# A change to a kernel

A Trainium2 kernel in raw Bass. Each change is traced through the code before it is run; then its result is given, and at the end why.

## The kernel

This version passes the check below. Parts that the changes do not touch are left out, as marked.

~~~python
from contextlib import ExitStack
import concourse.bass as bass
from concourse import mybir
F32 = mybir.dt.float32
F32R = mybir.dt.float32r
ALU = mybir.AluOpType
ACT = mybir.ActivationFunctionType
P = 128
HEAD = 32
HPG = P // HEAD
WINDOW = 64
KEYS = P + 2 * WINDOW
EPS = 1e-5
NEG = -3.0e38
DMA = 16
def bass_xattn_ffn(nc, x, ctx_rows, ctx_t, w_proj, b_proj, w_gates, u_gates, biases, w_out, u_out, b_out, in_c,
                   out, x1_dram, x2t_dram):
    B, T, D = x.shape
    TT = T // P
    G = D // P
    SCALE = float(HEAD) ** -0.5
    NG = 3
    UNITS = NG * G
    TILES = B * TT
    SLOTS = TILES * G
    ALL_UNITS = B * UNITS
    KSTEPS = 2 * G
    KEY0 = [max(P * t - WINDOW, 0) for t in range(TT)]
    SEEN = [min(P * (t + 1) + WINDOW, T) - KEY0[t] for t in range(TT)]
    MASK0 = [WINDOW + KEY0[t] - (P * t - WINDOW) for t in range(TT)]
    MASKW = KEYS + 2 * WINDOW
    OWN0 = [P * t - KEY0[t] for t in range(TT)]
    BLK = 32
    SIDES = []
    for t in range(TT):
        blocks = [(0, 0, 0), (0, 1, BLK), (1, 1, BLK)] if t > 0 else []
        if t < TT - 1:
            right = OWN0[t] + P
            blocks += [(2, 2, right), (3, 2, right), (3, 3, right + BLK)]
        SIDES.append(blocks)
    SIDE_Q = [slice(WINDOW if t == 0 else 0, WINDOW if t == TT - 1 else P) for t in range(TT)]
    FIRST_CELL = G * TT + 3
    OWN_BANKS = FIRST_CELL + 1
    WHOLE = OWN_BANKS // G
    XR = 4
    PAIR = 2
    chunks = [(gt, u, k) for gt in range(NG) for u in (1, 0) for k in range(0, G, PAIR)]
    NCH = len(chunks)
    cell_order = [(u, k) for u in range(2) for k in range(G)]
    cell_order += [(u, G + k) for u in range(2) for k in range(G)]
    cell_order += [(u, k) for u in range(2, UNITS - 1) for k in range(KSTEPS)]
# ... lines 52 to 57 left out
    PER_SLOT = [len(o) // (TT * G) for o in orders]
    def v_loads(i):
        if G * i >= OWN_BANKS:
            return 1 + (i % TT > 0) + (i % TT < TT - 1)
        return 2
    steps = []
# ... lines 64 to 67 left out
    late = []
    def cells(n):
        nonlocal cells_done
        for b, j in products[cells_done:cells_done + n]:
            u, _ = orders[b][j]
            steps.append(("cell", (b, j)))
            if j == last_of[b][u]:
                steps.append(("gate", UNITS * b + u))
                gates_due.append(("blend", UNITS * b + u))
                if u == UNITS - 1 or (b == 0 and u % NG == NG - 1):
                    last_renewal.append(("state", G * b + u // NG))
            if b > 0 and j == state_read:
                renewals.extend(("state", G * b + m) for m in range(G - 1))
        cells_done += min(n, len(products) - cells_done)
    def gates():
        due = gates_due + late
        late[:] = last_renewal
        steps.extend(due)
        gates_due.clear()
        last_renewal.clear()
    def renew():
        steps.extend(renewals)
        renewals.clear()
    def tile_steps(kind, i):
        if 0 <= i < TILES:
            steps.append((kind, i))
# ... lines 94 to 97 left out
    SPLIT_AT = {1: [0], 2: [1], G: [2, 3], 2 * G: [4, 5, 6], 3 * G: [7, 8, 9], 4 * G: [10, 11]}
    LOAD_AT = {0: [0, 1, 2], 1: [3], G - 1: [4], G: [5], G + 2: [6], G + 3: [7], 2 * G + 2: [8], 2 * G + 3: [9],
               3 * G: [10], 3 * G + 1: [11]}
    STATE_CHUNKS = [max(c for c in range(NCH) if chunks[c][:2] == (gt, 1)) for gt in range(NG)]
    row_at = {G + 1: 0, 3 * G + 1: 1, 4 * G + 1: 2}
    n = 0
    while cells_done < len(products):
        i, s = n // G, n % G
        steps.extend(("load_w", c) for c in LOAD_AT.get(n, []))
        early = n <= FIRST_CELL
        if s == 1 and early:
            tile_steps("resid", i - 1)
        if n - 1 in row_at:
            steps.append(("column", row_at[n - 1]))
        if n < SLOTS:
            steps.append(("turn", n))
        if s == 1 and early:
            tile_steps("stat2", i - 1)
            steps.extend(("rest", c) for c in SPLIT_AT.get(n - 1, [])[1:2])
        if s == 3 and early:
            tile_steps("ln1", i + 2)
# ... lines 119 to 122 left out
                tile_steps((None, "query", "turn2", "spread")[s], (None, i + 1, i - 1, i)[s])
# ... lines 124 to 127 left out
            tile_steps("ln2b", i - 1)
        if s == 3 and not early:
            tile_steps("mult", i)
        if early:
            tile_steps(("proj", "query", "turn2", "spread")[s], (i - 1, i + 1, i - 1, i)[s])
# ... lines 133 to 135 left out
            tile_steps("query_out", i + 1)
# ... lines 137 to 147 left out
        if s == 0:
            tile_steps("ln1b", i + 1)
            steps.extend(("rest", c) for c in SPLIT_AT.get(n, [])[0:1])
            tile_steps("bias", i + 1)
            if not early:
                tile_steps("proj", i - 1)
                tile_steps("resid", i - 1)
                tile_steps("stat2", i - 1)
            tile_steps("load_k", i + 2)
            tile_steps("load_v", i + 1) if i > 0 else None
        if s == 2:
            tile_steps("load_x", i + 3)
            if not early:
                tile_steps("ln1", i + 2)
        if s == 3 and early:
            tile_steps("mult", i)
        if s == 3 and i >= WHOLE:
            tile_steps("halves", i)
        if FIRST_CELL <= n < FIRST_CELL + 2:
            steps.append(("split_proj", PAIR * (n - FIRST_CELL)))
        steps.extend(("split", c) for c in SPLIT_AT.get(n, []))
        if 0 < n < G:
            steps.extend(("rest", c) for c in SPLIT_AT.get(n, []))
        if n == 0:
            steps.append(("half_bias", 0))
            steps.append(("halve_c0", 0))
        if n >= FIRST_CELL:
            cells(PER_SLOT[min((n - FIRST_CELL) // (TT * G), B - 1)] - 2)
# ... lines 176 to 182 left out
    RING = 8
# ... lines 184 to 190 left out
    H_RING = 6
    with ExitStack() as ctx:
        def sb(name, shape, dt):
            return ctx.enter_context(nc.sbuf_tensor(name, shape, dt))
        def pb(name):
            return ctx.enter_context(nc.psum_tensor(name, [P, 512], F32))
        def sem(name):
            return ctx.enter_context(nc.semaphore(name))
        gate_w = sb("gate_w", [P, NG, 2, 2, G, D], F32R)
        state = sb("state", [P, G, T], F32)
        with nc.sbuf_tensor("early_w", [P, 2 * G, D], F32) as early_w:
            raw_w = [early_w[:, k:k + PAIR, :] for k in range(0, 2 * G, PAIR)]
        RAW = len(raw_w)
        x2t_odd = sb("x2t_odd", [P, 2, G, T], F32R)
        x2t_even = sb("x2t_even", [P, 2, G, T], F32R)
        x2t = [x2t_even, x2t_odd]
# ... lines 207 to 214 left out
        queries = sb("queries", [P, G, P], F32)
        keys = sb("keys", [P, 2, G, KEYS], F32)
        values = sb("values", [P, 2, 2, D], F32)
        probs = sb("probs", [P, 2, HPG, KEYS], F32)
        probs_t = sb("probs_t", [P, 2 * HPG, P], F32)
        recip = sb("recip", [P, G, P], F32)
# ... lines 221 to 226 left out
        ident = sb("ident", [P, P], F32)
# ... lines 228 to 231 left out
        bias = sb("bias", [P, NG, G], F32)
# ... lines 233 to 243 left out
        ps_a = [pb(f"ps_a{h}") for h in range(HPG)]
        ps_v = pb("ps_v")
        ps_m = pb("ps_m")
        ps_g = [pb("ps_g0"), pb("ps_g1")]
        x_in = [sem(f"x_in{r}") for r in range(XR)]
        k_in = [sem("k_in0"), sem("k_in1")]
# ... lines 250 to 262 left out
        masked = sem("masked"); inverted = sem("inverted"); turned_b = sem("turned_b"); cleared = sem("cleared")
        attn_t = sem("attn_t"); x1_done = sem("x1_done")
        stat2 = sem("stat2"); aggr2 = sem("aggr2"); var2 = sem("var2"); x2_done = sem("x2_done"); x2_lo = sem("x2_lo")
# ... lines 266 to 269 left out
        q_ready = sem("q_ready"); expd = sem("expd"); turned_a = sem("turned_a"); recip_out = sem("recip_out")
        attn_round = sem("attn_round"); wp_hi = sem("wp_hi")
        x2_hi = sem("x2_hi"); w_hi = sem("w_hi"); gated = sem("gated"); c_hi = sem("c_hi")
        c0_hi = sem("c0_hi"); out_hi = sem("out_hi"); tanhed = sem("tanhed")
        q_turned = sem("q_turned"); scored = sem("scored"); turned = sem("turned"); turned_2 = sem("turned_2"); valued = sem("valued")
        spread = sem("spread"); projected = sem("projected"); state_used = sem("state_used")
# ... lines 276 to 285 left out
        x1_ring += [raw_wo[:, k, :] for k in range(G)] + [raw_uo[:, k, :] for k in range(G)]
        h_ring = [probs_t[:, HPG * r:HPG * (r + 1), :].rearrange("p a q -> p (a q)") for r in range(2)]
        h_ring += [xr[:, r, :] for r in range(XR)]
        x2t_home = {B - 1: x2t[(B - 1) % 2], B - 2: x2t[B % 2]}
        for r, b in enumerate(range(B - 3, 1, -1)):
            x2t_home[b] = gate_w[:, 1 + r // 2, r % 2]
        x2t_home[1] = x2t_home[B - 1]
        x2t_home[0] = x2t_home[B - 2]
        ps_turn = [ps_g[0] if n < OWN_BANKS else ps_a[0] for n in range(SLOTS)]
        ps_ring = ps_a + [ps_v, ps_m] + ps_g
        block = ctx.enter_context(nc.Block())
        def need(eng, s, n):
            if n > 0:
                eng.wait_ge(s, n)
        @block.sync
        def _(sp):
# ... lines 302 to 305 left out
            def load_x1(first, last):
                for o in range(first, last):
                    b, t = outs[o]
                    sp.dma_start(x1_ring[o % X1_RING], x1_rows[TT * b + t]).then_inc(x1_in[o % X1_RING], DMA)
            for kind, i in steps:
                b, t = (i // TT, i % TT) if isinstance(i, int) else (0, 0)
                if kind == "load_x":
                    need(sp, x1_out[i % XR], DMA * (i // XR))
                    need(sp, x2_done, i - XR + 1)
                    sp.dma_start(xr[:, i % XR, :], x_rows[i]).then_inc(x_in[i % XR], DMA)
                if kind == "load_k":
                    need(sp, scored, G * (i - 1))
                    sp.dma_start(keys[:, i % 2, :, 0:SEEN[t]], k_cols[b, :, :, KEY0[t]:KEY0[t] + SEEN[t]])\
                      .then_inc(k_in[i % 2], DMA)
                if kind == "load_v":
                    need(sp, valued, G * (i - 1))
                    own = P * t if G * i >= OWN_BANKS else KEY0[t]
                    sp.dma_start(values[:, i % 2, 0], ctx_rows[b, own:own + P, :]).then_inc(v_in[i % 2], DMA)
                    if G * i < OWN_BANKS:
                        sp.dma_start(values[0:SEEN[t] - P, i % 2, 1], ctx_rows[b, own + P:own + SEEN[t], :])\
                          .then_inc(v_in[i % 2], DMA)
                    if G * i >= OWN_BANKS and t > 0:
                        sp.dma_start(values[0:WINDOW, i % 2, 1], ctx_rows[b, own - WINDOW:own, :])\
                          .then_inc(v_in[i % 2], DMA)
# ... lines 330 to 334 left out
                if kind == "load_w":
                    gt, u, k = chunks[i]
                    rows = (u_gates if u else w_gates)[gt][k * P:(k + PAIR) * P, :]
                    need(sp, w_lo, PAIR * (i - RAW + 1))
                    sp.dma_start(raw_w[i % RAW], rows.rearrange("(k p) n -> p k n", p=P)).then_inc(w_in[i], DMA)
                if kind == "ln2b":
                    sp.wait_ge(x1_done, i + 1)
                    sp.dma_start(x1_rows[i], xr[:, i % XR, :]).then_inc(x1_out[i % XR], DMA)
                if kind == "turn2" and b < B - 2:
                    sp.wait_ge(x2_lo, i + 1)
                    sp.dma_start(x2t_dram[b, :, :, :, t * P:(t + 1) * P],
                                 x2t[b % 2][:, :, :, t * P:(t + 1) * P].bitcast(F32)).then_inc(x2t_out[b % 2], DMA)
                if kind == "load_out":
                    sp.wait_ge(scored, SLOTS)
                    sp.wait_ge(valued, SLOTS)
                    sp.dma_start(raw_wo, w_out.rearrange("(k p) n -> p k n", p=P)).then_inc(raw_in, DMA)
                    sp.dma_start(raw_uo, u_out.rearrange("(k p) n -> p k n", p=P)).then_inc(raw_in, DMA)
                    sp.wait_ge(xr_ready, TILES)
                    sp.dma_start(bp_row[:, :], b_out.partition_broadcast(P)).then_inc(bo_in, DMA)
                    sp.wait_ge(turned, SLOTS)
                    sp.wait_ge(turned_b, SLOTS)
                    for r in range(XR):
                        sp.wait_ge(x1_out[r], DMA * (TILES // XR))
                    load_x1(0, 4)
            def reload(b):
                for part in range(2):
                    sp.dma_start(x2t_home[b][:, part].bitcast(F32), x2t_dram[b, :, part]).then_inc(x2t_in[b], DMA)
# ... lines 362 to 391 left out
        def _(pool):
            pool.memset(ident[:, :], 0.0).then_inc(consts, 1)
            pool.memset(mask[:, :], 0.0).then_inc(consts, 1)
            pool.memset(half[:, :], -0.5).then_inc(consts, 1)
# ... lines 396 to 403 left out
            for kind, i in steps:
# ... lines 405 to 408 left out
                if kind == "bias":
                    pool.wait_ge(ln1, i + 1)
                    if i == 0:
                        pool.wait_ge(bp_in, DMA)
# ... lines 413 to 445 left out
        def _(pe):
            def product(ps, lhs, rhs, start, stop):
                pe.matmul(ps, lhs[0], rhs[0], start=start, stop=False)
                pe.matmul(ps, lhs[0], rhs[1], start=False, stop=False)
                return pe.matmul(ps, lhs[1], rhs[0], start=False, stop=stop)
            pe.wait_ge(consts, 4)
            for kind, i in steps:
                if kind == "query":
                    pe.wait_ge(ln1, i + 1)
                    need(pe, q_ready, i)
                    need(pe, x1_done, i - 1)
                    for g in range(G):
                        mm = pe.transpose(ps_m[:, g * P:(g + 1) * P], xn[:, g * P:(g + 1) * P], ident[:, :])
                    mm.then_inc(q_turned, 1)
                if kind == "score":
                    tile, g = i // G, i % G
                    if g == 0:
                        pe.wait_ge(k_in[tile % 2], DMA * (tile // 2 + 1))
                        pe.wait_ge(q_ready, tile + 1)
                    need(pe, masked, HPG * i)
                    if i - 2 >= OWN_BANKS:
                        pe.wait_ge(turned_a, i - 1)
                    seen = SEEN[tile % TT]
                    for h in range(HPG):
                        rows = slice(HEAD * h, HEAD * (h + 1))
                        mm = pe.matmul(ps_a[h][:, 0:seen], queries[rows, g, :], keys[rows, tile % 2, g, 0:seen],
                                       start=True, stop=True)
                    mm.then_inc(scored, 1)
                if kind == "turn":
                    own = OWN0[i // G % TT]
                    if i < OWN_BANKS:
                        need(pe, turned_a, i)
                        need(pe, turned_b, i)
                        for c in range(2):
                            some = min(SEEN[i // G % TT] - c * P, P)
                            for h in range(HPG):
                                pe.wait_ge(expd, HPG * i + h + 1)
                                mm = pe.transpose(ps_g[c][0:some, h * P:(h + 1) * P],
                                                  probs[:, i % 2, h, c * P:c * P + some], ident[:, :])
                            mm.then_inc((turned, turned_2)[c], 1)
                        continue
                    pe.wait_ge(masked, min(HPG * (i + 1) + 1, HPG * SLOTS))
                    for h in range(HPG):
                        pe.wait_ge(expd, HPG * i + h + 1)
                        mm = pe.transpose(ps_turn[i][:, h * P:(h + 1) * P], probs[:, i % 2, h, own:own + P], ident[:, :])
                    mm.then_inc(turned, 1)
                if kind == "value":
                    tile, g = i // G, i % G
                    pe.wait_ge(turned_a, i + 1)
                    pe.wait_ge(turned_b, i + 1)
                    if g == 0:
                        pe.wait_ge(v_in[tile % 2], DMA * sum(v_loads(j) for j in range(tile % 2, tile + 1, 2)))
                        need(pe, attn_t, tile)
                    if i < OWN_BANKS:
                        for c in range(2):
                            some = min(SEEN[tile % TT] - c * P, P)
                            for h in range(HPG):
                                d = slice(g * P + HEAD * h, g * P + HEAD * (h + 1))
                                mm = pe.matmul(ps_v[HEAD * h:HEAD * (h + 1), g * P:(g + 1) * P],
                                               values[0:some, tile % 2, c, d], probs_t[0:some, HPG * c + h, :],
                                               start=(c == 0), stop=(c == 1))
                        mm.then_inc(valued, 1)
                        continue
                    for h in range(HPG):
                        d = slice(g * P + HEAD * h, g * P + HEAD * (h + 1))
                        pe.matmul(ps_v[HEAD * h:HEAD * (h + 1), g * P:(g + 1) * P], values[:, tile % 2, 0, d],
                                  probs_t[:, h, :], start=True, stop=False)
                    side = SIDE_Q[tile % TT]
                    for h in range(HPG):
                        d = slice(g * P + HEAD * h, g * P + HEAD * (h + 1))
                        mm = pe.matmul(ps_v[HEAD * h:HEAD * (h + 1), g * P + side.start:g * P + side.stop],
                                       values[:, tile % 2, 1, d], probs_t[:, HPG + h, side],
                                       start=False, stop=True)
                    mm.then_inc(valued, 1)
                if kind == "row":
                    pe.wait_ge(c0_lo, 1)
                    pe.wait_ge(w_lo, PAIR * (STATE_CHUNKS[i] + 1))
                    pe.wait_ge(q_ready, min(n for n in row_at if row_at[n] == i) // G + 2)
                    for k in range(G):
                        for part in range(2):
                            mm = pe.matmul(ps_m[0:HEAD, :], c0_cols[:, k, :], gate_w[:, i, 1, part, k, :],
                                           start=(k == 0 and part == 0), stop=(k == G - 1 and part == 1))
                    mm.then_inc(row_done, 1)
                if kind == "spread":
                    pe.wait_ge(inv, G * (i + 1))
                    need(pe, q_ready, min(i + 2, TILES))
                    need(pe, x2_lo, i)
                    for g in range(G):
                        mm = pe.transpose(ps_m[:, g * P:(g + 1) * P], recip[:, g, :], ident[:, :])
                    mm.then_inc(spread, 1)
                if kind == "proj":
                    if i == 0:
                        pe.wait_ge(wp_in, DMA)
                    if i < WHOLE:
                        pe.wait_ge(attn_t, i + 1)
                        for k in range(G):
                            mm = pe.matmul(ps_m[:, :], attn[:, k, :], wp[:, k, :], start=(k == 0), stop=(k == G - 1))
                    else:
                        pe.wait_ge(wp_lo, G)
                        pe.wait_ge(attn_split, i - WHOLE + 1)
                        for k in range(G):
                            mm = product(ps_m[:, :], (attn_hi[:, k, :], attn_lo[:, k, :]),
                                         (proj_w[:, 0, k, :], proj_w[:, 1, k, :]), k == 0, k == G - 1)
                    mm.then_inc(projected, 1)
                if kind == "turn2":
                    pe.wait_ge(x2_done, i + 1)
                    need(pe, q_ready, min(i + 3, TILES))
                    need(pe, column_turned, len([n for n in row_at if n < G * (i + 1) + 2]))
                    for k in range(G):
                        mm = pe.transpose(ps_m[:, k * P:(k + 1) * P], x2[:, k * P:(k + 1) * P], ident[:, :])
                    mm.then_inc(x2_turned, 1)
                if kind == "cell":
                    b, j = i
                    u, part = orders[b][j]
                    m, gt, k = u // NG, u % NG, part % G
                    if j == 0:
                        pe.wait_ge(w_lo, PAIR * NCH)
                        pe.wait_ge(turned_a, OWN_BANKS)
                        pe.wait_ge(turned_b, OWN_BANKS)
                        pe.wait_ge(x2_lo, TT * (b + 1))
                    if j == first_of[b][u]:
                        need(pe, gated, UNITS * b + u - 1)
# ... lines 568 to 575 left out
                    if j == last_of[b][u]:
                        mm.then_inc(gate_sum, 1)
                    if b > 0 and j == state_read:
                        mm.then_inc(state_used, 1)
            for j, (b, t) in enumerate(items):
                ps = ps_ring[j % RING]
# ... lines 582 to 593 left out
                for k in range(G):
# ... lines 595 to 597 left out
                    else:
                        mm = product(ps[:, :], (x2t_home[b][:, 0, k, cols], x2t_home[b][:, 1, k, cols]),
                                     (wo_hi[:, k, :], wo_lo[:, k, :]), k == 0, k == G - 1)
                mm.then_inc(out_sum, 1)
        @block.scalar
        def _(act):
            act.dma_start(c0[:, :], in_c).then_inc(c_in, DMA)
            act.dma_start(bp_row[:, :], b_proj.partition_broadcast(P)).then_inc(bp_in, DMA)
            for gt in range(NG):
                act.dma_start(bias[:, gt, :], biases[gt]).then_inc(const_in, DMA)
            for kind, i in steps:
                if kind == "query_out":
                    act.wait_ge(q_turned, i + 1)
                    need(act, scored, G * i)
                    act.activation(queries[:, :, :], ps_m[:, :].rearrange("p (g q) -> p g q", g=G), ACT.Copy)\
                       .then_inc(q_ready, 1)
                if kind == "halve_c0":
                    act.wait_ge(c_in, DMA)
                    act.wait_ge(c0_zero, 1)
                    act.activation(c0_cols[:, :, 0], c0[:, :], ACT.Copy).then_inc(c0_hi, 1)
                if kind == "exp":
                    need(act, inverted, i - 2 * G + 1)
                    for h in range(HPG):
                        act.wait_ge(masked, HPG * i + h + 1)
                        row = probs[:, i % 2, h, 0:SEEN[i // G % TT]]
                        act.activation(row, row, ACT.Exp, bias=rowmin[:, i % 2, h:h + 1], scale=-1.0,
                                       accum_out=rowsum[:, i // G % 2, i % G, h:h + 1]).then_inc(expd, 1)
                if kind == "turn":
                    act.wait_ge(turned, i + 1)
                    need(act, valued, i)
                    act.activation(probs_t[:, 0:HPG, :], ps_turn[i][:, :].rearrange("p (a q) -> p a q", a=HPG), ACT.Copy)\
                       .then_inc(turned_a, 1)
                if kind == "spread":
                    act.wait_ge(spread, i + 1)
                    act.activation(attn, ps_m[:, :].rearrange("p (g q) -> p g q", g=G), ACT.Copy).then_inc(recip_out, 1)
                if kind == "halves":
                    act.wait_ge(attn_t, i + 1)
                    need(act, projected, i)
                    act.activation(attn_hi[:, :, :], attn, ACT.Copy).then_inc(attn_round, 1)
                if kind == "split_proj":
                    if i == 0:
                        act.wait_ge(wp_in, DMA)
                    for k in range(i, i + PAIR):
                        act.activation(proj_w[:, 0, k, :], wp[:, k, :], ACT.Copy).then_inc(wp_hi, 1)
                if kind == "turn2":
                    b, t = i // TT, i % TT
                    act.wait_ge(x2_turned, i + 1)
                    if t == 0 and b >= 2:
                        act.wait_ge(gate_sum, UNITS * (b - 1))
                        act.wait_ge(x2t_out[b % 2], DMA * TT * (b // 2))
                    act.activation(x2t[b % 2][:, 0, :, t * P:(t + 1) * P], ps_m[:, :].rearrange("p (k q) -> p k q", k=G),
                                   ACT.Copy).then_inc(x2_hi, 1)
                if kind == "split":
                    gt, u, k0 = chunks[i]
                    act.wait_ge(w_in[i], DMA)
                    for k in range(k0, k0 + PAIR):
                        act.activation(gate_w[:, gt, u, 0, k, :], raw_w[i % RAW][:, k - k0, :], ACT.Copy)\
                           .then_inc(w_hi, 1)
                if kind == "gate":
# ... lines 657 to 664 left out
                    act.activation(gate[:, min(gt, 1), :], ps_g[i % 2][:, :], ACT.Tanh,
                                   bias=(first_bias if b == 0 else bias)[:, gt, m:m + 1],
                                   scale=1.0 if gt == 0 else 0.5).then_inc(gated, 1)
                    if i == ALL_UNITS - 3:
                        act.wait_ge(raw_in, 2 * DMA)
                        for k in range(2 * G):
                            hi, raw = (wo_hi, raw_wo) if k < G else (uo_hi, raw_uo)
                            act.activation(hi[:, k % G, :], raw[:, k % G, :], ACT.Copy).then_inc(out_hi, 1)
                if kind == "state":
                    b, m = i // G, i % G
                    need(act, state_used, b)
                    act.wait_ge(cell, i + 1)
                    act.activation(state_hi[:, m, :], state[:, m, :], ACT.Copy, scale=0.5).then_inc(c_hi, 1)
            for o in range(len(outs)):
                row = h_ring[o % H_RING]
# ... lines 680 to 682 left out
        def _(dve):
            dve.wait_ge(consts, 6)
            for kind, i in steps:
# ... lines 686 to 694 left out
                if kind == "ln1b":
# ... lines 696 to 698 left out
                    if i - 2 < WHOLE:
                        need(dve, projected, i - 1)
                    else:
                        dve.wait_ge(attn_split, i - 1 - WHOLE)
                    dve.tensor_scalar(xn[:, :], xr[:, i % XR, :], mv1[:, r, 0:1], rs1[:, r:r + 1],
                                      ALU.subtract, ALU.mult).then_inc(ln1, 1)
                if kind == "score":
                    t = i // G % TT
                    dve.wait_ge(scored, i + 1)
                    need(dve, expd, HPG * (i - 1))
                    if i - 2 >= OWN_BANKS:
                        dve.wait_ge(turned_b, i - 1)
                    for h in range(HPG):
                        dve.tensor_tensor_reduce(probs[:, i % 2, h, 0:SEEN[t]], ps_a[h][:, 0:SEEN[t]],
                                                 mask[:, MASK0[t]:MASK0[t] + SEEN[t]], -SCALE, -NEG, ALU.add, ALU.min,
                                                 rowmin[:, i % 2, h:h + 1]).then_inc(masked, 1)
                if kind == "recip":
                    r, g = i // G % 2, i % G
                    dve.wait_ge(expd, HPG * (i + 1))
                    need(dve, inv, i - 2 * G + 1)
                    dve.reciprocal(invsum[:, r, g, :], rowsum[:, r, g, :]).then_inc(inverted, 1)
                if kind == "turn" and i < OWN_BANKS:
                    some = min(SEEN[i // G % TT] - P, P)
                    dve.wait_ge(turned_2, i + 1)
                    need(dve, valued, i)
                    dve.tensor_copy(probs_t[0:some, HPG:2 * HPG, :],
                                    ps_g[1][0:some, :].rearrange("p (a q) -> p a q", a=HPG)).then_inc(turned_b, 1)
                if kind == "sides":
                    dve.wait_ge(expd, HPG * (i + 1))
                    need(dve, valued, i)
                    if i == OWN_BANKS:
                        dve.memset(probs_t[:, HPG:2 * HPG, :], 0.0).then_inc(cleared, 1)
                        dve.wait_ge(cleared, 1)
                    for queries_of, keys_of, col in SIDES[i // G % TT]:
                        q = slice(BLK * queries_of, BLK * (queries_of + 1))
                        turn = dve.transpose(probs_t[BLK * keys_of:BLK * (keys_of + 1), HPG:2 * HPG, q],
                                             probs[q, i % 2, :, col:col + BLK])
                    turn.then_inc(turned_b, 1)
                if kind == "mult":
                    dve.wait_ge(recip_out, i + 1)
                    dve.wait_ge(valued, G * (i + 1))
                    dve.tensor_tensor(tile_row[:, :], ps_v[:, :], tile_row[:, :], ALU.mult).then_inc(attn_t, 1)
                if kind == "resid":
                    row = xr[:, i % XR, :]
                    dve.wait_ge(projected, i + 1)
                    dve.wait_ge(xr_ready, i + 1)
                    dve.tensor_tensor(row, ps_m[:, :], row, ALU.add).then_inc(x1_done, 1)
                if kind == "stat2":
                    r = i % 2
                    row = xr[:, i % XR, :]
                    dve.wait_ge(x1_done, i + 1)
                    dve.bn_stats(st2[:, r, :], row).then_inc(stat2, 1)
                    dve.wait_ge(stat2, i + 1)
                    dve.bn_aggr(mv2[:, r, :], st2[:, r, :]).then_inc(aggr2, 1)
                    dve.wait_ge(aggr2, i + 1)
                    need(dve, rstd2, i - 1)
                    dve.tensor_scalar(ve2[:, r:r + 1], mv2[:, r, 1:2], EPS, None, ALU.add).then_inc(var2, 1)
                if kind == "ln2b":
                    r = i % 2
                    dve.wait_ge(rstd2, i + 1)
                    dve.wait_ge(q_turned, min(i + 3, TILES))
                    dve.tensor_scalar(x2[:, :], xr[:, i % XR, :], mv2[:, r, 0:1], rs2[:, r:r + 1],
                                      ALU.subtract, ALU.mult).then_inc(x2_done, 1)
                if kind == "turn2":
                    b, t = i // TT, i % TT
                    cols = slice(t * P, (t + 1) * P)
                    dve.wait_ge(x2_hi, i + 1)
                    dve.tensor_tensor(x2t[b % 2][:, 1, :, cols], ps_m[:, :].rearrange("p (k q) -> p k q", k=G),
                                      x2t[b % 2][:, 0, :, cols].bitcast(F32), ALU.subtract).then_inc(x2_lo, 1)
                if kind == "halve_c0":
                    dve.memset(c0_cols[:, :, :].bitcast(F32), 0.0).then_inc(c0_zero, 1)
                    dve.wait_ge(c0_hi, 1)
                    dve.tensor_tensor(c0_cols[:, :, 1], c0[:, :], c0_cols[:, :, 0].bitcast(F32), ALU.subtract)\
                       .then_inc(c0_lo, 1)
                if kind == "column":
# ... lines 774 to 776 left out
                    for a in range(0, P, BLK):
                        row_part = ps_m[0:BLK, :].rearrange("p (m j) -> p m j", j=P)[:, :, a:a + BLK]
                        turn = dve.transpose(column_t[a:a + BLK, :, :], row_part)
                    turn.then_inc(column_turned, 1)
                    dve.wait_ge(column_turned, i + 1)
                    scale = 0.5 if i else 1.0
                    dve.scalar_tensor_tensor(out=first_bias[:, i, :], in0=column_t[:, :, 0], scalar=scale,
                                             in1=bias[:, i, :], op0=ALU.mult, op1=ALU.add).then_inc(column_sum, 1)
                    dve.wait_ge(column_sum, i + 1)
                    dve.scalar_tensor_tensor(out=first_bias[:, i, :], in0=column_t[:, :, 1], scalar=scale,
                                             in1=first_bias[:, i, :], op0=ALU.mult, op1=ALU.add).then_inc(biased, 1)
                if kind == "half_bias":
                    dve.wait_ge(const_in, DMA * NG)
                    dve.tensor_scalar(bias[:, 1:NG, :], bias[:, 1:NG, :], 0.5, None, ALU.mult).then_inc(bias_half, 1)
                if kind == "blend":
                    b, m, gt = i // UNITS, i % UNITS // NG, i % NG
                    if gt == 1:
                        dve.wait_ge(gated, i + 1)
                        dve.scalar_tensor_tensor(out=gate[:, 0, :], in0=gate[:, 1, :], scalar=1.0, in1=gate[:, 0, :],
                                                 op0=ALU.add, op1=ALU.mult).then_inc(in_gate, 1)
                    if gt == 2 and b == 0:
                        dve.wait_ge(c_in, DMA)
# ... lines 799 to 806 left out
                    if gt == 2 and b > 0:
                        dve.wait_ge(gated, i + 1)
                        dve.scalar_tensor_tensor(out=gate[:, 1, :], in0=gate[:, 1, :], scalar=1.0, in1=state[:, m, :],
                                                 op0=ALU.add, op1=ALU.mult).then_inc(kept, 1)
                        dve.wait_ge(kept, G * b + m + 1)
                        dve.scalar_tensor_tensor(out=state[:, m, :], in0=gate[:, 1, :], scalar=0.5, in1=gate[:, 0, :],
                                                 op0=ALU.mult, op1=ALU.add).then_inc(cell, 1)
                    if i == ALL_UNITS - 2:
                        for k in range(2 * G):
# ... lines 816 to 844 left out
def kernel(x, ctx_1024, L0_xattn_W_proj, L0_xattn_b_proj, L0_ffn_wf, L0_ffn_uf, L0_ffn_bf, L0_ffn_wi,
# ... lines 846 to 849 left out
    def transposed(a):
        return np.ascontiguousarray(np.swapaxes(np.asarray(a), -1, -2))
    def columns(a):
        return np.ascontiguousarray(np.asarray(a).reshape(-1, P).T)
# ... lines 854 to 864 left out
    d = {n: nc.dram_tensor(n, a.shape, mybir.dt.from_np(a.dtype), kind="ExternalInput").ap()
         for n, a in arrays.items()}
    out = nc.dram_tensor("out", arrays["x"].shape, F32, kind="ExternalOutput").ap()
    x1_dram = nc.dram_tensor("x1_dram", arrays["x"].shape, F32, kind="Internal").ap()
    B, T, D = arrays["x"].shape
    x2t_dram = nc.dram_tensor("x2t_dram", (B, P, 2, D // P, T), F32, kind="Internal").ap()
# ... lines 871 to 876 left out
~~~

## The check

Each version is built for the chip and then run in the instruction-level simulator with its race detector on. The run must end, and the outputs must be finite and agree with the reference within bounds. A version can fail by a data race, a semaphore race, a deadlock, NaN or inf, wrong values, a read of memory that it has not written, or a refusal by the build. The simulator fills memory that was never written with NaN and refuses most reads of bytes that still belong to an earlier tile. The race detector takes semaphore waits and drains, with what follows from them, as order. Queue order serves between TensorE's matmuls and transposes, except in the row-tile case below; on another engine it does not order a compute instruction's write after an earlier compute instruction's read, whatever the distance. It also counts as data races, when nothing orders them, two engines on one PSUM bank and 32-partition quadrant, reads included; two matmuls from different row tiles of one tiling mode into one bank and quadrant; and two Pool instructions in which different Q7 cores both read or both write the same 16 partitions, the cores being counted from each operand's start partition. A wait on an engine's compute instruction covers its earlier compute instructions. Most reads of SBUF or PSUM bytes last written under another tensor's name are refused, padding included.

## Change 1, to the kernel above

~~~diff
--- before.py
+++ after.py
@@ -42,6 +42,8 @@
     FIRST_CELL = G * TT + 3
     OWN_BANKS = FIRST_CELL + 1
     WHOLE = OWN_BANKS // G
+    TWOS = 2 * TT + 1
+    FIRST_TWO = G * TWOS
     XR = 4
     PAIR = 2
     chunks = [(gt, u, k) for gt in range(NG) for u in (1, 0) for k in range(0, G, PAIR)]
@@ -103,6 +105,51 @@
     n = 0
     while cells_done < len(products):
         i, s = n // G, n % G
+        if n >= FIRST_TWO:
+            both = [m for m in (n, n + 1) if m < SLOTS]
+            ahead = [m for m in (n + 2, n + 3) if m < SLOTS]
+            steps.extend(("turn", m) for m in both)
+            if s == 0:
+                tile_steps("query", i + 1)
+            else:
+                tile_steps("turn2", i - 1)
+                tile_steps("spread", i)
+            cells(4)
+            steps.extend(("score", m) for m in ahead[:1])
+            steps.extend(("exp", m) for m in ahead[:1])
+            steps.extend(("score", m) for m in ahead[1:])
+            if s == 0:
+                tile_steps("query_out", i + 1)
+            steps.extend(("value", m) for m in both)
+            if s == 2:
+                tile_steps("mult", i)
+            gates()
+            if s == 0:
+                tile_steps("proj", i - 1)
+            cells(4)
+            steps.extend(("exp", m) for m in ahead[1:])
+            if s == 2:
+                tile_steps("halves", i)
+            gates()
+            for m in ahead:
+                steps.extend([("recip", m), ("sides", m)])
+            cells(4)
+            if s == 0:
+                tile_steps("resid", i - 1)
+                tile_steps("stat2", i - 1)
+                tile_steps("load_k", i + 1)
+                tile_steps("load_v", i + 1)
+                tile_steps("ln1", i + 2)
+                tile_steps("ln2b", i - 1)
+            else:
+                tile_steps("load_x", i + 3)
+                tile_steps("ln1b", i + 2)
+                tile_steps("bias", i + 2)
+            renew()
+            n += 2
+            if n == SLOTS + G:
+                steps.append(("load_out", 0))
+            continue
         steps.extend(("load_w", c) for c in LOAD_AT.get(n, []))
         early = n <= FIRST_CELL
         if s == 1 and early:
@@ -153,8 +200,11 @@
                 tile_steps("proj", i - 1)
                 tile_steps("resid", i - 1)
                 tile_steps("stat2", i - 1)
-            tile_steps("load_k", i + 2)
+            if i + 2 < TWOS:
+                tile_steps("load_k", i + 2)
             tile_steps("load_v", i + 1) if i > 0 else None
+        if n == FIRST_TWO - 3:
+            tile_steps("load_k", TWOS)
         if s == 2:
             tile_steps("load_x", i + 3)
             if not early:
@@ -163,6 +213,10 @@
             tile_steps("mult", i)
         if s == 3 and i >= WHOLE:
             tile_steps("halves", i)
+        if n == FIRST_TWO - 1:
+            steps += [("exp", n + 2), ("recip", n + 2), ("sides", n + 2)]
+            tile_steps("ln1b", i + 2)
+            tile_steps("bias", i + 2)
         if FIRST_CELL <= n < FIRST_CELL + 2:
             steps.append(("split_proj", PAIR * (n - FIRST_CELL)))
         steps.extend(("split", c) for c in SPLIT_AT.get(n, []))
@@ -291,7 +345,14 @@
             x2t_home[b] = gate_w[:, 1 + r // 2, r % 2]
         x2t_home[1] = x2t_home[B - 1]
         x2t_home[0] = x2t_home[B - 2]
-        ps_turn = [ps_g[0] if n < OWN_BANKS else ps_a[0] for n in range(SLOTS)]
+        ps_turn = [ps_g[0] if n < OWN_BANKS else ps_a[n % 2 if n >= FIRST_TWO else 0] for n in range(SLOTS)]
+        ps_x2 = [ps_a[2] if i + 1 >= TWOS else ps_m for i in range(TILES)]
+        sides_t = keys[:, 1].rearrange("p g k -> p (g k)").rearrange("p (h q) -> p h q", q=P)
+        own_home = [probs_t[:, 0:HPG] if n < FIRST_TWO or n % 2 == 0 else probs_t[:, HPG:2 * HPG] for n in range(SLOTS)]
+        side_home = [sides_t[:, HPG * (n % 2):HPG * (n % 2) + HPG] if n >= FIRST_TWO else probs_t[:, HPG:2 * HPG]
+                     for n in range(SLOTS)]
+        score_at = [KEYS * (n % 2) if n >= FIRST_TWO + 2 else 0 for n in range(SLOTS)]
+        key_home = [i % 2 if i < TWOS else 0 for i in range(TILES)]
         ps_ring = ps_a + [ps_v, ps_m] + ps_g
         block = ctx.enter_context(nc.Block())
         def need(eng, s, n):
@@ -314,9 +375,9 @@
                     need(sp, x2_done, i - XR + 1)
                     sp.dma_start(xr[:, i % XR, :], x_rows[i]).then_inc(x_in[i % XR], DMA)
                 if kind == "load_k":
-                    need(sp, scored, G * (i - 1))
-                    sp.dma_start(keys[:, i % 2, :, 0:SEEN[t]], k_cols[b, :, :, KEY0[t]:KEY0[t] + SEEN[t]])\
-                      .then_inc(k_in[i % 2], DMA)
+                    need(sp, scored, G * (i if i >= TWOS else i - 1))
+                    sp.dma_start(keys[:, key_home[i], :, 0:SEEN[t]], k_cols[b, :, :, KEY0[t]:KEY0[t] + SEEN[t]])\
+                      .then_inc(k_in[key_home[i]], DMA)
                 if kind == "load_v":
                     need(sp, valued, G * (i - 1))
                     own = P * t if G * i >= OWN_BANKS else KEY0[t]
@@ -454,22 +515,30 @@
                     pe.wait_ge(ln1, i + 1)
                     need(pe, q_ready, i)
                     need(pe, x1_done, i - 1)
+                    if i > TWOS:
+                        pe.wait_ge(recip_out, i - 1)
                     for g in range(G):
                         mm = pe.transpose(ps_m[:, g * P:(g + 1) * P], xn[:, g * P:(g + 1) * P], ident[:, :])
                     mm.then_inc(q_turned, 1)
                 if kind == "score":
                     tile, g = i // G, i % G
                     if g == 0:
-                        pe.wait_ge(k_in[tile % 2], DMA * (tile // 2 + 1))
+                        pe.wait_ge(k_in[key_home[tile]], DMA * key_home[:tile + 1].count(key_home[tile]))
                         pe.wait_ge(q_ready, tile + 1)
-                    need(pe, masked, HPG * i)
-                    if i - 2 >= OWN_BANKS:
-                        pe.wait_ge(turned_a, i - 1)
+                    if i >= FIRST_TWO + 2:
+                        pe.wait_ge(masked, HPG * (i - i % 2))
+                        pe.wait_ge(turned_a, i - i % 2)
+                        if g == 0:
+                            pe.wait_ge(x2_lo, tile - 1)
+                    else:
+                        need(pe, masked, HPG * i)
+                        if i - 2 >= OWN_BANKS:
+                            pe.wait_ge(turned_a, i - 1)
                     seen = SEEN[tile % TT]
                     for h in range(HPG):
                         rows = slice(HEAD * h, HEAD * (h + 1))
-                        mm = pe.matmul(ps_a[h][:, 0:seen], queries[rows, g, :], keys[rows, tile % 2, g, 0:seen],
-                                       start=True, stop=True)
+                        mm = pe.matmul(ps_a[h][:, score_at[i]:score_at[i] + seen], queries[rows, g, :],
+                                       keys[rows, key_home[tile], g, 0:seen], start=True, stop=True)
                     mm.then_inc(scored, 1)
                 if kind == "turn":
                     own = OWN0[i // G % TT]
@@ -484,7 +553,10 @@
                                                   probs[:, i % 2, h, c * P:c * P + some], ident[:, :])
                             mm.then_inc((turned, turned_2)[c], 1)
                         continue
-                    pe.wait_ge(masked, min(HPG * (i + 1) + 1, HPG * SLOTS))
+                    if i >= FIRST_TWO:
+                        pe.wait_ge(masked, HPG * (i - i % 2 + 2))
+                    else:
+                        pe.wait_ge(masked, HPG * (i + 1) + 1)
                     for h in range(HPG):
                         pe.wait_ge(expd, HPG * i + h + 1)
                         mm = pe.transpose(ps_turn[i][:, h * P:(h + 1) * P], probs[:, i % 2, h, own:own + P], ident[:, :])
@@ -509,12 +581,12 @@
                     for h in range(HPG):
                         d = slice(g * P + HEAD * h, g * P + HEAD * (h + 1))
                         pe.matmul(ps_v[HEAD * h:HEAD * (h + 1), g * P:(g + 1) * P], values[:, tile % 2, 0, d],
-                                  probs_t[:, h, :], start=True, stop=False)
+                                  own_home[i][:, h, :], start=True, stop=False)
                     side = SIDE_Q[tile % TT]
                     for h in range(HPG):
                         d = slice(g * P + HEAD * h, g * P + HEAD * (h + 1))
                         mm = pe.matmul(ps_v[HEAD * h:HEAD * (h + 1), g * P + side.start:g * P + side.stop],
-                                       values[:, tile % 2, 1, d], probs_t[:, HPG + h, side],
+                                       values[:, tile % 2, 1, d], side_home[i][:, h, side],
                                        start=False, stop=True)
                     mm.then_inc(valued, 1)
                 if kind == "row":
@@ -529,7 +601,7 @@
                 if kind == "spread":
                     pe.wait_ge(inv, G * (i + 1))
                     need(pe, q_ready, min(i + 2, TILES))
-                    need(pe, x2_lo, i)
+                    need(pe, x2_lo if i < TWOS else x1_done, i)
                     for g in range(G):
                         mm = pe.transpose(ps_m[:, g * P:(g + 1) * P], recip[:, g, :], ident[:, :])
                     mm.then_inc(spread, 1)
@@ -543,6 +615,8 @@
                     else:
                         pe.wait_ge(wp_lo, G)
                         pe.wait_ge(attn_split, i - WHOLE + 1)
+                        if i + 1 >= TWOS:
+                            pe.wait_ge(q_ready, min(i + 3, TILES))
                         for k in range(G):
                             mm = product(ps_m[:, :], (attn_hi[:, k, :], attn_lo[:, k, :]),
                                          (proj_w[:, 0, k, :], proj_w[:, 1, k, :]), k == 0, k == G - 1)
@@ -551,8 +625,10 @@
                     pe.wait_ge(x2_done, i + 1)
                     need(pe, q_ready, min(i + 3, TILES))
                     need(pe, column_turned, len([n for n in row_at if n < G * (i + 1) + 2]))
+                    if i + 1 >= TWOS:
+                        pe.wait_ge(masked, min(HPG * (G * (i + 1) + 4), HPG * SLOTS))
                     for k in range(G):
-                        mm = pe.transpose(ps_m[:, k * P:(k + 1) * P], x2[:, k * P:(k + 1) * P], ident[:, :])
+                        mm = pe.transpose(ps_x2[i][:, k * P:(k + 1) * P], x2[:, k * P:(k + 1) * P], ident[:, :])
                     mm.then_inc(x2_turned, 1)
                 if kind == "cell":
                     b, j = i
@@ -624,8 +700,8 @@
                                        accum_out=rowsum[:, i // G % 2, i % G, h:h + 1]).then_inc(expd, 1)
                 if kind == "turn":
                     act.wait_ge(turned, i + 1)
-                    need(act, valued, i)
-                    act.activation(probs_t[:, 0:HPG, :], ps_turn[i][:, :].rearrange("p (a q) -> p a q", a=HPG), ACT.Copy)\
+                    need(act, valued, i - i % 2 if i >= FIRST_TWO else i)
+                    act.activation(own_home[i], ps_turn[i][:, :].rearrange("p (a q) -> p a q", a=HPG), ACT.Copy)\
                        .then_inc(turned_a, 1)
                 if kind == "spread":
                     act.wait_ge(spread, i + 1)
@@ -645,8 +721,8 @@
                     if t == 0 and b >= 2:
                         act.wait_ge(gate_sum, UNITS * (b - 1))
                         act.wait_ge(x2t_out[b % 2], DMA * TT * (b // 2))
-                    act.activation(x2t[b % 2][:, 0, :, t * P:(t + 1) * P], ps_m[:, :].rearrange("p (k q) -> p k q", k=G),
-                                   ACT.Copy).then_inc(x2_hi, 1)
+                    act.activation(x2t[b % 2][:, 0, :, t * P:(t + 1) * P],
+                                   ps_x2[i][:, :].rearrange("p (k q) -> p k q", k=G), ACT.Copy).then_inc(x2_hi, 1)
                 if kind == "split":
                     gt, u, k0 = chunks[i]
                     act.wait_ge(w_in[i], DMA)
@@ -704,12 +780,13 @@
                                       ALU.subtract, ALU.mult).then_inc(ln1, 1)
                 if kind == "score":
                     t = i // G % TT
-                    dve.wait_ge(scored, i + 1)
+                    dve.wait_ge(scored, i + 2 - i % 2 if i >= FIRST_TWO + 2 else i + 1)
                     need(dve, expd, HPG * (i - 1))
                     if i - 2 >= OWN_BANKS:
                         dve.wait_ge(turned_b, i - 1)
                     for h in range(HPG):
-                        dve.tensor_tensor_reduce(probs[:, i % 2, h, 0:SEEN[t]], ps_a[h][:, 0:SEEN[t]],
+                        dve.tensor_tensor_reduce(probs[:, i % 2, h, 0:SEEN[t]],
+                                                 ps_a[h][:, score_at[i]:score_at[i] + SEEN[t]],
                                                  mask[:, MASK0[t]:MASK0[t] + SEEN[t]], -SCALE, -NEG, ALU.add, ALU.min,
                                                  rowmin[:, i % 2, h:h + 1]).then_inc(masked, 1)
                 if kind == "recip":
@@ -725,13 +802,16 @@
                                     ps_g[1][0:some, :].rearrange("p (a q) -> p a q", a=HPG)).then_inc(turned_b, 1)
                 if kind == "sides":
                     dve.wait_ge(expd, HPG * (i + 1))
-                    need(dve, valued, i)
+                    dve.wait_ge(valued, i - i % 2 if i >= FIRST_TWO else i)
                     if i == OWN_BANKS:
-                        dve.memset(probs_t[:, HPG:2 * HPG, :], 0.0).then_inc(cleared, 1)
+                        dve.memset(side_home[i], 0.0).then_inc(cleared, 1)
                         dve.wait_ge(cleared, 1)
+                    if i == FIRST_TWO:
+                        dve.memset(sides_t, 0.0).then_inc(cleared, 1)
+                        dve.wait_ge(cleared, 2)
                     for queries_of, keys_of, col in SIDES[i // G % TT]:
                         q = slice(BLK * queries_of, BLK * (queries_of + 1))
-                        turn = dve.transpose(probs_t[BLK * keys_of:BLK * (keys_of + 1), HPG:2 * HPG, q],
+                        turn = dve.transpose(side_home[i][BLK * keys_of:BLK * (keys_of + 1), :, q],
                                              probs[q, i % 2, :, col:col + BLK])
                     turn.then_inc(turned_b, 1)
                 if kind == "mult":
@@ -763,7 +843,7 @@
                     b, t = i // TT, i % TT
                     cols = slice(t * P, (t + 1) * P)
                     dve.wait_ge(x2_hi, i + 1)
-                    dve.tensor_tensor(x2t[b % 2][:, 1, :, cols], ps_m[:, :].rearrange("p (k q) -> p k q", k=G),
+                    dve.tensor_tensor(x2t[b % 2][:, 1, :, cols], ps_x2[i][:, :].rearrange("p (k q) -> p k q", k=G),
                                       x2t[b % 2][:, 0, :, cols].bitcast(F32), ALU.subtract).then_inc(x2_lo, 1)
                 if kind == "halve_c0":
                     dve.memset(c0_cols[:, :, :].bitcast(F32), 0.0).then_inc(c0_zero, 1)
~~~

### Trace

1. Hunks in order.
- TWOS = 2·TT+1 and FIRST_TWO = G·TWOS are new.
- The slot loop gets a two-slot branch from n = FIRST_TWO, with its own order of turn, query, score, value, proj and the DVE steps.
- load_k is held back for tiles from TWOS, with one extra at n = FIRST_TWO−3. At n = FIRST_TWO−1 there are added exp, recip, sides, ln1b and bias steps.
- New names: ps_x2 (ps_a[2] or ps_m), sides_t (over keys[:,1]), own_home, side_home, score_at, key_home. ps_turn alternates ps_a[0] and ps_a[1].
- load_k: the scored wait and the k_in index.
- PE query: a recip_out wait. PE score: masked, turned_a and x2_lo waits, plus a column offset. PE turn: the masked bound. PE value: new sources. PE spread: x1_done in place of x2_lo. PE proj: a q_ready wait. PE turn2: a masked wait and a new bank.
- ACT turn and turn2: homes and banks. DVE score, sides and turn2: waits and homes.

2. Sizes. `ps_ring` tensors are [P, 512], and "p (k q)" with k=G=D/P together with a cell product of T columns points to G = 4. TT is not printed; T = 512 (TT = 4) is the likely value and is used for numbers below: FIRST_CELL 19, OWN_BANKS 20, WHOLE 5, TWOS 9, FIRST_TWO 36. The argument about tile counts is also kept symbolic. TILES = B·TT must exceed TWOS+1 for tile TWOS+1 to exist. `x2t_home` names B−2 and B−3 and turn2 has `b < B - 2`, so B is likely at least 3, giving 12 tiles against 10 with TT = 4.

3. Keys slot 1 becomes sides_t. key_home gives tile 7 slot 1, tile 8 slot 0, and tile 9 onward slot 0. Is slot 1 still read by scores when `dve.memset(sides_t, 0.0)` runs? Tile 7's scores are slots 28..31. DVE has by then done score steps of slots 32 and up, with `dve.wait_ge(scored, ...)`, so those PE reads are covered. Elements per partition: G·KEYS = 4·256 = 1024 = 8·128, so the view holds eight [P,P] blocks. k_in[0] for tile 9 counts tiles 0,2,4,6,8,9 = 6 loads, and load_k(9) at n = 33 waits `scored >= 36`, which is every score of tile 8. Closed.

4. ps_a banks. A pair of scores writes columns 0.. and 256.. of one bank. Does the second matmul hurt the first? `start=True` clears bits, not data, and neither result accumulates afterwards. The four heads go to four banks, so different row tiles do not share one. DVE waits `scored, i + 2 - i % 2`, so it reads only after both writes, and PE waits `masked, HPG * (i - i % 2)` before the next pair. For a turn at slot 36, PE waits masked ≥ 4·38 before writing ps_a[0]; the pair 38, 39 then waits `turned_a` ≥ 38. Both sides close on printed lines.

5. ps_a[2] for x2: turn2 of tile 8 sits at n = 38 and waits masked ≥ 4·(4·9+4) = 160, which is scores 0..39, all issued by n = 36. The next user is score 40 (g = 0, tile 10), which waits `x2_lo, tile - 1` = 9, exactly turn2 of tile 8. No conflict.

6. Now PE order in the new branch at s = 0, loop tile i:
- turn n, turn n+1
- `tile_steps("query", i + 1)`
- cells, score n+2, score n+3, value n, value n+1
- `tile_steps("proj", i - 1)`

In the old part, proj(i−1) is a step of s = 0 and query(i+1) of s = 1, so proj came before query. The new branch reverses them. Do the waits of query allow that?

7. The query waits, with q as the tile: `pe.wait_ge(ln1, i + 1)`, `need(pe, q_ready, i)`, `need(pe, x1_done, i - 1)`, and the new `if i > TWOS: pe.wait_ge(recip_out, i - 1)`. The x1_done line is context and stays. First trip, n = 36, i = 9, q = 10: ln1 ≥ 11, q_ready ≥ 10, x1_done ≥ 9, recip_out ≥ 9.
- ln1 ≥ 11: ln1b(10) was added at n = 35 (`i + 2` with i = 8). Its `attn_split` wait is 10−1−5 = 4, i.e. tiles 5..8, and halves(8) is appended before it. Satisfiable.
- q_ready ≥ 10: query_out(9), from the old loop. Satisfiable.
- recip_out ≥ 9: spreads 0..8, the last from loop tile 8. Satisfiable.
- x1_done ≥ 9: the only printed increment is in resid, `.then_inc(x1_done, 1)`, so resid of tiles 0..8 must be done.

8. Where is resid(8)? In the old loop, at tile 8, `tile_steps("proj", i - 1)` and resid give tile 7. So tile 8 belongs to the new branch: proj(8) at n = 36, resid(8) at n = 36. DVE resid(8) does `dve.wait_ge(projected, i + 1)`, that is projected ≥ 9. projected is raised by PE's proj, and proj(8) is issued on PE after query(10). PE's stream is blocked at query(10), so proj(8) never issues, projected stays at 8, and x1_done stays at 8.

9. Could a left-out line (119–147) already issue proj(8)? The printed proj placements cover each tile once, and the new branch itself begins with proj(TWOS−1). Another copy would raise projected twice for one tile, so none is presumed.

10. Cross-check from the other side: proj has the new `pe.wait_ge(q_ready, min(i + 3, TILES))`. For proj(8) that is q_ready ≥ 11, which is query_out(10), hence query(10) first. So proj(8) needs query(10), while query(10) needs x1_done ≥ 9, which needs proj(8). The cycle is closed by waits as well as by queue order. Symbolically: query(TWOS+1) needs TWOS residuals, and resid(TWOS−1) needs proj(TWOS−1), which is later. The value of TT does not matter.

11. The remaining places, briefly. spread(9) waits x1_done ≥ 9, ordered after proj(8) in intent. The ACT turn of slot 37 writes probs_t[:, HPG:2·HPG], last held by sides of slot 35; it waits `valued` ≥ 36, which covers those reads. `side_home[OWN_BANKS]` is still probs_t, so the first memset is unchanged in effect. DVE transpose writes into sides_t in 32-blocks, SBUF to SBUF, which is legal.

12. Weighing: the bank, home and key changes close on their waits, and no race was found in the slots before FIRST_TWO. The circular wait at query(TWOS+1) is met on every schedule, on the first trip of the new branch. The forecast is a hang, with PE held on x1_done and DVE eventually on projected.

Verdict before the run: it deadlocks (chance of passing: 4 in 100).

### Result

The version deadlocked.

~~~text
DeadlockException: Deadlock detected!
simulate(): machine quiescent with 13 timeline(s) still parked — deadlock:
  Core 0: PE waits for DVE, DVE waits for PE.
  Core 0: PE is stuck at I-3003 (EventSemaphore, just before kernel.py:521): x1_done (Sem174) is 8 and must be >= 9. DVE I-12163 (TensorTensor, kernel.py:825) would add 1, but comes 38 instructions after I-12125, where DVE is stuck; 23 more instructions would add to it.
  Core 0: DVE is stuck at I-12125 (EventSemaphore, just before kernel.py:788): scored (Sem207) is 38 and must be >= 40. PE I-3026 (Matmult, kernel.py:540) would add 1, but comes 21 instructions after I-3003, where PE is stuck; 89 more instructions would add to it.
  Core 0: SP is stuck at I-183 (DMACopy, kernel.py:379): scored (Sem207) is 38 and must be >= 40. PE I-3026 (Matmult, kernel.py:540) would add 1, but comes 21 instructions after I-3003, where PE is stuck; 89 more instructions would add to it.
  Core 0: ACT is stuck at I-9525 (Activation, kernel.py:699): masked (Sem169) is 152 and must be >= 153. DVE I-14787 (ISA, kernel.py:788) would add 1, but comes 2 instructions after I-12125, where DVE is stuck; 359 more instructions would add 
~~~

## Trying a fix

Steps 7, 8 and 10 found it: PE parks at query(10), x1_done 8 of 9, before proj(8), so resid(8) never comes; DVE, SP and ACT follow. Query now precedes proj, so ps_m last held resid(i - 3): the bound must be i - 2 beyond TWOS.

~~~diff
--- before.py
+++ after.py
@@ -515,5 +515,5 @@
                     pe.wait_ge(ln1, i + 1)
                     need(pe, q_ready, i)
-                    need(pe, x1_done, i - 1)
+                    need(pe, x1_done, i - 2 if i > TWOS else i - 1)
                     if i > TWOS:
                         pe.wait_ge(recip_out, i - 1)
~~~

Query(10) then needs x1_done 8, which the run reached. Its wait on recip_out covers spread(8), the last user of ps_m; proj(8) follows behind q_ready 11, and spread(9) behind x1_done 9, so each turn of the bank stays ordered. The risk is what the hang hid: the rest of the two-slot branch, its last tiles and left-out waits on shared buffers. The printed waits there appear to close, which favours a pass. Chance of passing: 80 in 100.

The patched version passed the check.

The run confirms that the deadlock is gone and that the rest of the two-slot branch passes; it does not test the branch's hunks singly, and the patched version was not run on a chip. The patch cures the fault, adds no order and gives up no part of the change. "ps_m last held resid(i - 3)" is false: spread(i - 2) came later, as the forecast itself has it for spread(8). Nor "must" the bound be i - 2: the kept recip_out wait already orders the bank behind spread(i - 2) and what came before it, and i - 2 is the highest count that can be met there.

## Why change 1 failed

The case turns on one rule: on an engine's in-order stream, here PE's, a wait must not need an increment that depends on a later instruction of the same stream. In the old loop proj stood one slot ahead of query, so the kept `need(pe, x1_done, i - 1)` could be met.

A chip would be expected to hang too: the Trainium skill's page on debugging hangs lists unsatisfiable semaphore waits as a cause of hangs (chip not run).

The trace in hindsight. The verdict was right, by the true cause: steps 7 and 8 decide it, and step 10 rightly adds that proj(8)'s q_ready wait closes the cycle a second way.

Step 12 is false in "DVE eventually on projected": DVE parks on scored, 38 against 40, at score(38), which precedes resid(8) in its stream, so it does not reach that projected wait.

Step 2's guess TT = 4 is confirmed: x1_done >= 9 at query(10) gives TWOS 9. Step 9 presumed no other proj(8) in the left-out lines, and x1_done stopping at 8 agrees. The bank and home checks of steps 3 to 5 and 11 reach the right result, and the patched version keeps those lines.

To carry over. When a software-pipelined loop swaps two steps on one in-order engine, check every wait that was kept from the old order: its count must be reachable without any later instruction of that engine, here x1_done for the tile whose proj had moved behind the query.
